# A change to a kernel

A Trainium2 kernel in raw Bass. Each change is traced through the code before it is run; then its result is given, and at the end why.

## The inputs

From the reference program:

~~~python
kernel_name = 'mk_xattn_seq_d2_seqx_r4_9bab84'
~~~

The reference program's inputs, by name, type and shape:

~~~text
x: float32 [8, 256, 256]
ctx_768: float32 [8, 77, 192]
mask_BxS2_if1: int32 [8, 77]
L0_xattn_ln1_g: float32 [4, 256]
L0_xattn_ln1_b: float32 [4, 256]
L0_xattn_w_qkv: float32 [4, 256, 3072]
L0_xattn_w_sa_o: float32 [4, 1024, 256]
L0_xattn_b_sa_o: float32 [4, 256]
L0_xattn_ln2_g: float32 [4, 256]
L0_xattn_ln2_b: float32 [4, 256]
L0_xattn_w_q: float32 [4, 256, 1024]
L0_xattn_w_kv: float32 [4, 192, 2048]
L0_xattn_w_ca_o: float32 [4, 1024, 256]
L0_xattn_b_ca_o: float32 [4, 256]
L0_xattn_ln3_g: float32 [4, 256]
L0_xattn_ln3_b: float32 [4, 256]
L0_xattn_w_ff1: float32 [4, 256, 1024]
L0_xattn_b_ff1: float32 [4, 1024]
L0_xattn_w_ff2: float32 [4, 1024, 256]
L0_xattn_b_ff2: float32 [4, 256]
L1_xattn_Wq: float32 [256, 2048]
L1_xattn_Wk: float32 [192, 2048]
L1_xattn_Wv: float32 [192, 2048]
L1_xattn_Wo: float32 [2048, 256]
L1_xattn_gamma: float32 [256]
L1_xattn_beta: float32 [256]
~~~

## The kernel

This version passes the check below. Parts that the changes do not touch are left out, as marked.

~~~python
from contextlib import ExitStack
import concourse.bass as bass
from concourse import mybir
F32 = mybir.dt.float32
F32R = mybir.dt.float32r
I32 = mybir.dt.int32
ALU = mybir.AluOpType
ACT = mybir.ActivationFunctionType
AX = mybir.AxisListType
P = 128
L = 4
B = 8
S = 256
C = 256
H = 16
D = 64
KC = 77
KP = 78
# ... lines 19 to 22 left out
NPAIR = H // 2
CH = 1024
NA_LOW, NB, NC, NA_HIGH = 4, 8, 4, 4
# ... lines 26 to 34 stand in the diff
A_V_DONE = [A_VNTH[1], A_VNTH[5], A_VNTH[9], A_VNTH[11]]
# ... lines 36 to 45 stand in the diff
        def sb(name, shape, dt=F32):
            return ctx.enter_context(nc.sbuf_tensor(name, shape, dt))
        def sem(name):
            return ctx.enter_context(nc.semaphore(name))
        w0h, w0l = sb("w0h", [P, 8 * CH], F32R), sb("w0l", [P, 8 * CH], F32R)
        w1h, w1l = sb("w1h", [P, 8 * CH], F32R), sb("w1l", [P, 8 * CH], F32R)
        staged = sb("staged", [P, CH])
        xres = sb("xres", [P, B + 1, 2, C])
        norm = sb("norm", [P, 2, C])
        htr = norm
        hTh, hTl = sb("hTh", [P, 2, S], F32R), sb("hTl", [P, 2, S], F32R)
        prob = sb("prob", [P, 2, 512])
        with nc.sbuf_tensor("landed", [P, 6 * CH], F32) as landed:
# ... lines 59 to 61 left out
        pth, ptl = sb("pth", [P, 2, 512], F32R), sb("ptl", [P, 2, 512], F32R)
        part = sb("part", [P, S])
        otr = sb("otr", [P, 2, S])
# ... lines 65 to 71 stand in the diff
        vare = sb("vare", [P, 2])
        rstd = sb("rstd", [P, 2])
        half = sb("half", [P, 2])
        ones = sb("ones", [P, 1])
# ... lines 76 to 81 left out
        sc = [ctx.enter_context(nc.psum_tensor(f"sc{i}", [P, 512], F32)) for i in range(2)]
        pt = [ctx.enter_context(nc.psum_tensor(f"pt{i}", [P, 512], F32)) for i in range(2)]
        pv = [ctx.enter_context(nc.psum_tensor(f"pv{i}", [P, 512], F32)) for i in range(2)]
        pj = ctx.enter_context(nc.psum_tensor("pj", [P, 512], F32))
        po = ctx.enter_context(nc.psum_tensor("po", [P, 512], F32))
        def f(ap):
# ... lines 88 to 93 stand in the diff
        setup_g = sem("setup_g")
        setup_v = sem("setup_v")
        met = sem("met")
        ln_st = sem("ln_st")
        ln_mv = sem("ln_mv")
        ln_ve = sem("ln_ve")
        ln_rs = sem("ln_rs")
# ... lines 101 to 106 left out
        v_full = sem("v_full")
        v_hi = sem("v_hi")
        v_free = sem("v_free")
        zeroed = sem("zeroed")
        ctx_in = sem("ctx_in")
        ctx_b = sem("ctx_b")
# ... lines 113 to 128 left out
        b_sc = sem("b_sc")
# ... lines 130 to 174 left out
        out_done = sem("out_done")
# ... lines 176 to 180 left out
        def barrier(eng, k):
            eng.drain().then_inc(met, 1)
            eng.wait_ge(met, 4 * k)
# ... lines 184 to 186 left out
            pe.matmul(o, wh, ml, start=False, stop=False, skip_group_check=lint)
            return pe.matmul(o, wl, mh, start=False, stop=stop, skip_group_check=lint)
# ... lines 189 to 211 stand in the diff
            return xres[:, bass.ds(b, 1), :, :].rearrange("p o q c -> p (o q) c")
        def ln_stats(dve, b, n):
            for q in range(2):
                last = dve.bn_stats(stats[:, q, :], xs(b)[:, q, :])
            last.then_inc(ln_st, 1)
            dve.wait_ge(ln_st, n + 1)
            dve.memset(pace[:, :], 0.0)
            for q in range(2):
                last = dve.bn_aggr(mv[:, q, :], stats[:, q, :])
            last.then_inc(ln_mv, 1)
        def ln_rstd(pool, n):
            pool.wait_ge(ln_mv, n + 1)
            pool.tensor_tensor(vare[:, :], mv[:, :, 1], eps[:, :].to_broadcast([P, 2]), ALU.add).then_inc(ln_ve, 1)
            pool.wait_ge(ln_ve, n + 1)
            pool.tensor_tensor(rstd[:, :], vare[:, :], half[:, :], ALU.pow).then_inc(ln_rs, 1)
        def ln_apply(dve, b, n):
            dve.wait_ge(ln_rs, n + 1)
            dve.wait_ge(ln_hT, n + GIVEN)
            for q in range(2):
                last = dve.tensor_scalar(norm[:, q, :], xs(b)[:, q, :], mv[:, q, 0:1], rstd[:, q:q + 1],
                                         ALU.subtract, ALU.mult)
            last.then_inc(ln_nm, 1)
        def ln_turn(pe, use, n, bank=pj, full=pj_full, free=pj_free):
            pe.wait_ge(ln_nm, n + 1)
            pe.wait_ge(free, use - 1 + GIVEN)
            for c in range(2):
                for q in range(2):
                    last = pe.transpose(bank[:, c * S + q * P:c * S + (q + 1) * P],
                                        norm[:, q, c * P:(c + 1) * P], ident[:, :])
# ... lines 241 to 250 stand in the diff
            act.activation(hTh[:, :, :], htr[:, :, :], ACT.Copy).then_inc(hi, 1)
# ... lines 252 to 270 stand in the diff
            else:
                hi, lo = (w[:, bass.ds(dst + half_ * 512, 512)] for w in reg)
            pool.tensor_tensor(hi, src, ones[:, :].to_broadcast([P, 512]), ALU.mult).then_inc(w_hi, 1)
            pool.wait_ge(w_hi, n * 2 + half_ + 1)
            last = pool.tensor_tensor(lo, src, f(hi), ALU.subtract)
            if half_:
                last.then_inc(w_lo, 1)
        def a_qk_pe(pe, i, use, ln):
            pe.wait_ge(pj_free, use - 1 + GIVEN)
            pe.wait_ge(ln_hT, ln + GIVEN)
            at = QK_AT[i // 2] + (i % 2) * 512
            for qk in range(2):
                for c in range(2):
                    w = at + qk * 256 + c * P
                    last = mm3(pe, pj[:, qk * S:(qk + 1) * S], cols(W0, w, w + P),
                               (hTh[:, c, :], hTl[:, c, :]), c == 0, c == 1)
            last.then_inc(pj_full, 1)
# ... lines 288 to 290 left out
        def a_qk_dve(dve, i, use):
            dve.wait_ge(pj_hi, use)
            dve.tensor_tensor(qkl[:, i % 2, :], pj[:, :], f(qkh[:, i % 2, :]), ALU.subtract).then_inc(pj_free, 1)
        vb = pv[1]
        def a_v_pe(pe, v, use, ln):
            i, tile = v
            pe.wait_ge(v_free, use - 1 + GIVEN)
            pe.wait_ge(ln_hT, ln + GIVEN)
            for kt in ((0, 1) if tile is None else (tile,)):
                for c in range(2):
                    w = V_AT[i] + c * 256
                    last = mm3(pe, vb[:, kt * 256:(kt + 1) * 256],
                               (hTh[:, c, kt * P:(kt + 1) * P], hTl[:, c, kt * P:(kt + 1) * P]),
                               cols(W0, w, w + 256), c == 0, c == 1)
            last.then_inc(v_full, 1)
# ... lines 306 to 312 left out
        def a_v_act(act, v, use):
            hi, lo, src = v_parts(v)
            act.wait_ge(v_full, use)
            act.activation(hi, src, ACT.Copy).then_inc(v_hi, 1)
        def a_v_dve(dve, v, use):
            hi, lo, src = v_parts(v)
            dve.wait_ge(v_hi, use)
            dve.tensor_tensor(lo, src, f(hi), ALU.subtract).then_inc(v_free, 1)
        def a_slot_pe(pe, a, h, mode):
# ... lines 322 to 333 left out
            if new:
                p, j = h // 2, h % 2
                pe.wait_ge(pj_free, a.uses + p + GIVEN)
# ... lines 337 to 345 left out
            if old(3) and (new or h - 3 < 0):
# ... lines 347 to 349 left out
                pe.wait_ge(v_free, a.vuses + A_V_DONE[hh // 4] - (A_VUSES if h < 3 else 0) + GIVEN)
                if old(4):
                    pe.wait_ge(a_ot, N(4))
                for kt in range(2):
                    v = vhl[:, (hh // 4) % 2, kt, hh % 4, :]
                    pe.matmul(pv[0][:, 0:S], v, pth[:, m, kt * S:(kt + 1) * S], start=kt == 0, stop=False)
# ... lines 356 to 362 stand in the diff
                p = ((h - 7) // 2) % NPAIR
                pe.wait_ge(a_ol, a.pairs + (h - 7) // 2 + 1)
                if p == 0 and mode != "first":
                    pe.wait_ge(a_xr, a.t)
                for q in range(2):
                    qs = slice(q * P, (q + 1) * P)
                    w = O_AT + p * 256
# ... lines 370 to 376 stand in the diff
        def a_slot_act(act, a, h, mode):
            new, old = mode != "tail", (lambda k: h - k >= 0 or mode != "first")
# ... lines 379 to 385 left out
            if old(3) and (new or h - 3 < 0):
# ... lines 387 to 390 left out
                src, dst = (slice(D, P), slice(0, D)) if j == 0 else (slice(0, D), slice(D, P))
                act.activation(part[dst, :], pv[0][src, 0:S], ACT.Copy).then_inc(a_pc, 1)
            if new:
# ... lines 394 to 397 left out
                for q in range(2):
                    last = act.activation(prob[:, m, q * S:(q + 1) * S], sc[m][:, q * S:(q + 1) * S], ACT.Exp,
# ... lines 400 to 410 stand in the diff
                if h == A_LN + 1:
                    ln_hi(act, a.vuses + A_VNTH[A_LN], v_free, v_hi)
        def a_slot_dve(dve, a, h, mode, b):
# ... lines 414 to 416 left out
            if old(1) and (new or h - 1 < 0):
# ... lines 418 to 426 stand in the diff
            if new and h == A_LN + 2:
                ln_lo(dve, a.vuses + A_VNTH[A_LN], v_hi)
            if h == 6 and mode != "first":
                residual(dve, a_op, a.pairs, a_xr, b - 1, a.biases)
            if new:
# ... lines 432 to 434 left out
                dve.wait_ge(a_mx, N(0))
# ... lines 436 to 442 stand in the diff
                    .then_inc(a_pl, 1)
            if old(3) and (new or h - 3 < 0):
# ... lines 445 to 447 left out
                if j == 0 and old(7):
# ... lines 449 to 458 stand in the diff
            dve.tensor_tensor(xs(b), po[:, :].rearrange("p (q c) -> p q c", q=2), xs(b), ALU.add)\
                .then_inc(done, 1)
        def add_bias(pool, b, st):
            bias = brow[:, st:st + 1, :].to_broadcast([P, 2, C])
            pool.tensor_tensor(xs(b), xs(b), bias, ALU.add).then_inc(xb, 1)
# ... lines 464 to 470 left out
        def a_slot_pool(pool, a, h, mode, b, l):
            new, old = mode != "tail", (lambda k: h - k >= 0 or mode != "first")
            N = lambda k: a.heads + (h - k) + 1
            if old(1) and (new or h - 1 < 0):
                v = prob[:, (h - 1) % 2, :].rearrange("p (q k) -> p q k", q=2)
                pool.wait_ge(a_rc, N(1))
                pool.tensor_tensor(v, v, rsum[:, (h - 1) % 2, 0:2].unsqueeze(2).to_broadcast([P, 2, S]),
                                   ALU.mult).then_inc(a_nm, 1)
# ... lines 479 to 485 left out
            if new and h == 8:
                ln_rstd(pool, a.lns + 1)
# ... lines 488 to 493 stand in the diff
        kbk = vhl[:, :, 1, :, :].rearrange("p m h d -> p m (h d)")
# ... lines 495 to 500 left out
        def b_qk_pe(pe, i, use, ln, ctx_b):
            pe.wait_ge(pj_free, use - 1 + GIVEN)
            pe.wait_ge(ln_hT, ln + GIVEN)
            for c in range(2):
                w = BQ + i * 256 + c * P
                mm3(pe, pj[:, 0:S], cols(W1, w, w + P), (hTh[:, c, :], hTl[:, c, :]), c == 0, c == 1)
            for e in range(2):
                w = BK + i * 256 + e * P
                last = mm3(pe, pj[:, S:S + KP], cols(W1, w, w + P),
                           (ctxs(cTh, e, ctx_b, KP), ctxs(cTl, e, ctx_b, KP)), e == 0, e == 1)
            last.then_inc(pj_full, 1)
        def b_qk_act(act, i, use):
            act.wait_ge(pj_full, use)
            m = i % 2
            act.activation(qkh[:, m, 0:S], pj[:, 0:S], ACT.Copy)
            for j in range(2):
                r = slice(D * j, D * j + D)
                last = act.activation(kbk[r, m, j * KP:(j + 1) * KP], pj[r, S:S + KP], ACT.Copy)
            last.then_inc(pj_hi, 1)
        def b_qk_dve(dve, i, use):
            dve.wait_ge(pj_hi, use)
            m = i % 2
            dve.tensor_tensor(qkl[:, m, 0:S], pj[:, 0:S], f(qkh[:, m, 0:S]), ALU.subtract)
            for j in range(2):
                r = slice(D * j, D * j + D)
                last = dve.tensor_tensor(kbk[r, m, 2 * KP + j * KP:2 * KP + (j + 1) * KP],
                                         pj[r, S:S + KP], f(kbk[r, m, j * KP:(j + 1) * KP]), ALU.subtract)
            last.then_inc(pj_free, 1)
# ... lines 529 to 535 left out
        def b_v_act(act, i, use):
            act.wait_ge(v_full, use)
            act.activation(vhl[0:KC, i % 2, 0, :, 0:D], vb[0:KC, 0:256].rearrange("p (h d) -> p h d", h=4),
                           ACT.Copy).then_inc(v_hi, 1)
        def b_v_dve(dve, i, use):
            dve.wait_ge(v_hi, use)
            dve.tensor_tensor(vhl[0:KC, i % 2, 0, :, D:2 * D],
                              vb[0:KC, 0:256].rearrange("p (h d) -> p h d", h=4),
                              f(vhl[0:KC, i % 2, 0, :, 0:D]), ALU.subtract).then_inc(v_free, 1)
        def b_slot_pe(pe, a, p, mode, b):
# ... lines 546 to 557 left out
            if new:
                m = p % 2
                pe.wait_ge(pj_free, a.uses + p + GIVEN)
                if old(2):
                    pe.wait_ge(b_ex, N(2))
                for q in range(2):
                    qs = slice(q * P, (q + 1) * P)
                    last = mm3(pe, sc[m][:, q * 2 * KP:(q + 1) * 2 * KP], (qkh[:, m, qs], qkl[:, m, qs]),
# ... lines 566 to 572 stand in the diff
                pe.wait_ge(b_pl, N(3))
                pe.wait_ge(v_free, a.vuses + B_V_OF[pp // 2] - (B_VUSES if p < 3 else 0) + GIVEN)
# ... lines 575 to 582 left out
            if new and p % 2 == 0:
                if p == 0:
                    pe.wait_ge(ctx_b, a.contexts + 1)
# ... lines 586 to 599 left out
        def b_slot_act(act, a, p, mode):
            new, old = mode != "tail", (lambda k: p - k >= 0 or mode != "first")
            N = lambda k: a.pairs + (p - k) + 1
            if old(2) and (new or p - 2 < 0):
# ... lines 604 to 607 left out
                act.activation(pth[0:KC, m, :], pt[m][0:KC, :], ACT.Copy).then_inc(b_ph, 1)
            if new:
# ... lines 610 to 613 left out
                for k in range(4):
                    q, j = k // 2, k % 2
                    last = act.activation(prob[:, m, k * KC:(k + 1) * KC],
                                          sc[m][:, q * 2 * KP + j * KP:q * 2 * KP + j * KP + KC], ACT.Exp,
# ... lines 618 to 626 stand in the diff
                act.wait_ge(b_pv, N(3))
                if old(4):
                    act.wait_ge(b_ot, a.pairs2 + (p - 4) * 2 + 2)
                for j in range(2):
                    src, dst = (slice(D, P), slice(0, D)) if j == 0 else (slice(0, D), slice(D, P))
# ... lines 632 to 637 left out
        def b_slot_dve(dve, a, p, mode, b):
# ... lines 639 to 655 left out
            if new:
                dve.wait_ge(b_sc, N(0))
# ... lines 658 to 660 left out
                dve.tensor_scalar(nbias[:, m, :], nmax[:, m, :], SCALE, None, ALU.mult).then_inc(b_nb, 1)
# ... lines 662 to 665 left out
            if new:
# ... lines 667 to 680 stand in the diff
            dve.wait_ge(free, value)
            for src, dst in ((cTh, cbh), (cTl, cbl)):
                last = dve.tensor_copy(dst, f(src[:, :, b * KP:(b + 1) * KP]) if isinstance(b, int)
                                       else f(src[:, :, bass.ds(b * KP, KP)]))
            last.then_inc(ctx_b, 1)
        def b_slot_pool(pool, a, p, mode, b, l):
# ... lines 687 to 702 left out
            if new and p == 5:
                pool.wait_ge(ln_nm, a.lns + 1)
                add_bias(pool, b, 1)
        g_raw = [prob[:, 0, 0:S], prob[:, 0, S:2 * S], prob[:, 1, 0:S], prob[:, 1, S:2 * S]]
        g_hi = [pth[:, i // 2, (i % 2) * S:(i % 2 + 1) * S] for i in range(4)]
        g_lo = [ptl[:, i // 2, (i % 2) * S:(i % 2 + 1) * S] for i in range(4)]
        f1 = [sc[0], sc[1], pt[0], pt[1]]
        def c_slot_pe(pe, a, m, mode):
# ... lines 711 to 726 left out
            if new:
                pe.wait_ge(ln_hT, a.lns + 1 + GIVEN)
# ... lines 729 to 735 left out
            if projects and m > 0:
# ... lines 737 to 742 stand in the diff
            if m == 7:
# ... lines 744 to 750 stand in the diff
            N = lambda k: a.pairs + (m - k) + 1
            if m == 3 and mode != "first":
                residual(dve, c_f2, a.pairs, c_xr, b - 1, a.biases)
            if new:
# ... lines 755 to 757 left out
                if m >= 4 or mode != "first":
# ... lines 759 to 769 stand in the diff
                ln_rstd(pool, a.lns + 1)
            pool.wait_ge(c_gh, N(0))
            pool.tensor_tensor(g_lo[m % 4], g_raw[m % 4], f(g_hi[m % 4]), ALU.subtract).then_inc(c_gw, 1)
            if m == 5:
                pool.wait_ge(ln_nm, a.lns + 1)
                add_bias(pool, b, 2)
        def run(eng, stage, l, bar, pre, slot, slots, tails):
            def at(b):
                return At(eng, l, b, stage)
            a = at(0)
# ... lines 780 to 789 stand in the diff
            barrier(eng, bar)
        ctx_raw0 = prob[:, :, :].rearrange("p m n -> p (m n)")[:, 0:CW]
# ... lines 792 to 796 left out
        MB = brow[:, :, :].rearrange("p m n -> p (m n)")[:, 0:B * KC]
# ... lines 798 to 809 left out
        def final_sync(sp):
            for i in range(12):
                if i == 0:
                    sp.wait_ge(met, 4 * (END - 1))
                if i == 4:
                    sp.wait_ge(w_lo, NSTREAM)
# ... lines 816 to 859 left out
        def final_pe(pe):
# ... lines 861 to 897 left out
            def slot(t, b4, k, mode):
# ... lines 899 to 913 left out
                if old(1) and (new or k < 1):
# ... lines 915 to 918 left out
                    for h in range(4):
                        last = pe.transpose(pt[m][0:KC, h * P:(h + 1) * P],
                                            prob[:, m, h * KC:(h + 1) * KC], ident[:, :])
# ... lines 922 to 928 stand in the diff
                        m = [w[:, 4096 + k * 1024:4096 + (k + 1) * 1024].rearrange("p (h e c) -> p h e c", h=2, e=2)
# ... lines 930 to 950 left out
        def final_act(act):
# ... lines 952 to 969 left out
            def slot(t, b4, k, mode):
                new, old = mode != "tail", (lambda j: k - j >= 0 or mode != "first")
                N = lambda j: t * 4 + (k - j) + 1
                if old(1) and (new or k < 1):
                    m = (k - 1) % 2
                    act.wait_ge(f_tp, N(1))
                    if old(3):
                        act.wait_ge(f_op, N(3))
                    act.activation(pth[0:KC, m, :], pt[m][0:KC, :], ACT.Copy).then_inc(f_ph, 1)
                if not new:
                    return
                if k == 3:
                    act.wait_ge(f_sc, N(0))
                    x_hi(t + 1)
                m = k % 2
                act.wait_ge(f_nb, N(0))
                for h in range(4):
                    v = prob[:, m, h * KC:(h + 1) * KC]
                    last = act.activation(v, v, ACT.Exp, bias=nbias[:, m, h:h + 1], scale=SCALE_F,
                                          accum_out=psums[:, m, h:h + 1])
                last.then_inc(f_ex, 1)
                act.wait_ge(fv_ab, N(0))
                if mode != "first" or t:
                    act.wait_ge(f_op, t * 4 - (2 if k < 2 else 0))
                act.activation(vo_dst(k)[0], pv[k % 2][0:KC, :], ACT.Copy).then_inc(fv_ah, 1)
            halves(act, before, slot)
        def final_dve(dve):
# ... lines 997 to 1021 left out
            def slot(t, b4, k, mode):
                new, old = mode != "tail", (lambda j: k - j >= 0 or mode != "first")
                N = lambda j: t * 4 + (k - j) + 1
                if old(1) and (new or k < 1):
# ... lines 1026 to 1029 left out
                    hi, lo = vo_dst((k - 1) % 4)
# ... lines 1031 to 1040 left out
                if new:
# ... lines 1042 to 1046 left out
                    bias = MB[:, span(t * KC, KC)].unsqueeze(1).to_broadcast([P, 4, KC])
                    dve.tensor_tensor(v, sc[m][:, 0:KOH].rearrange("p (h k) -> p h k", h=4)[:, :, 0:KC],
                                      bias, ALU.add).then_inc(f_mb, 1)
# ... lines 1050 to 1064 left out
                if k == 2 and mode != "first":
# ... lines 1066 to 1070 left out
                    dve.wait_ge(f_st, t)
                    dve.memset(pace[:, :], 0.0)
# ... lines 1073 to 1086 stand in the diff
                                                        GB[:, 1, :], ALU.mult, ALU.add)
                    last.then_inc(f_y, 1)
            halves(dve, before, slot)
        def final_pool(pool):
            def slot(t, b4, k, mode):
                new, old = mode != "tail", (lambda j: k - j >= 0 or mode != "first")
                if old(1) and (new or k < 1):
                    m = (k - 1) % 2
                    v = prob[:, m, 0:PAIRC].rearrange("p (h k) -> p h k", h=4)
                    pool.wait_ge(f_rc, t * 4 + k)
# ... lines 1097 to 1113 stand in the diff
            final_sync(sp)
        def layers(eng, body):
            with eng.Fori(0, L) as l:
# ... lines 1117 to 1166 stand in the diff
        @block.vector
        def _(dve):
            dve.sem_inc(pj_free, GIVEN)
# ... lines 1170 to 1206 stand in the diff
        @block.gpsimd
        def _(pool):
            pool.memset(ident[:, :], 0.0).then_inc(setup_g, 1)
# ... lines 1210 to 1215 stand in the diff
            last.then_inc(setup_g, 1)
            pool.wait_ge(setup_g, 3)
# ... lines 1218 to 1232 stand in the diff
def _chunks(v):
    import numpy as np
# ... lines 1235 to 1239 left out
    def a_chunks(l):
        w = v["L0_xattn_w_qkv"][l]
        q, k, vv = w[:, 0:1024], w[:, 1024:2048], w[:, 2048:3072]
        qk = np.stack([tiles(q, 128), tiles(k, 128)], axis=0).transpose(1, 3, 0, 2, 4)
        vg = tiles(vv, 256).transpose(0, 2, 1, 3)
        o = tiles(v["L0_xattn_w_sa_o"][l], 256)
        o = o.reshape(128, 2, 1024)
# ... lines 1247 to 1253 stand in the diff
        q = tiles(v["L0_xattn_w_q"][l], 128).transpose(0, 2, 1, 3).reshape(128, 2, 1024)
# ... lines 1255 to 1276 left out
def kernel(**inputs):
    import numpy as np
    import concourse.bacc as bacc
# ... lines 1280 to 1292 stand in the diff
        "par": par, "rows": rows, "rows_f": np.stack([v["L1_xattn_gamma"], v["L1_xattn_beta"]]),
# ... lines 1294 to 1302 left out
~~~

## The check

Each version is built for the chip and then run in the instruction-level simulator with its race detector on. The run must end, and the outputs must be finite and agree with the reference within bounds. A version can fail by a data race, a semaphore race, a deadlock, NaN or inf, wrong values, a read of memory that it has not written, or a refusal by the build. The simulator fills memory that was never written with NaN and refuses most reads of bytes that still belong to an earlier tile.

## Change 1, to the kernel above

~~~diff
--- before.py
+++ after.py
@@ -26,9 +26,9 @@
 PER_LAYER = NA_LOW + NB + NC + NA_HIGH
 NSTREAM = NA_HIGH + L * PER_LAYER
 NCHUNK = NSTREAM + 12
-CW = (B + 1) * KP
-QK_USES = 1 + NPAIR * B
-LAYER_USES = 2 * QK_USES + B + 1
+CW = B * KP
+QK_USES = NPAIR * B
+LAYER_USES = 2 * QK_USES + B
 A_V = {1: (0, 1), 3: (1, 0), 5: (1, 1), 7: (2, 0), 9: (2, 1), 11: (3, None), 15: (0, 0)}
 A_LN = 12
 A_VNTH = {h: n + 1 for n, h in enumerate(sorted([*A_V, A_LN]))}
@@ -36,10 +36,10 @@
 A_VUSES = 8
 B_VUSES = 5
 B_V_OF = [1, 2, 3, 5]
-LAYER_VUSES = 2 + A_VUSES * B + 1 + B_VUSES * B
+LAYER_VUSES = (A_VUSES + B_VUSES) * B
 O_AT = 0
-QK_AT = [4 * CH, 5 * CH, 6 * CH, 2 * CH]
-V_AT = [7 * CH, 7 * CH + 512, 3 * CH, 3 * CH + 512]
+QK_AT = [4 * CH, 6 * CH, 7 * CH, 2 * CH]
+V_AT = [5 * CH, 5 * CH + 512, 3 * CH, 3 * CH + 512]
 LOW_ORDER = [0, 3, 2, 1]
 def build(nc, x, ctx_t, mask, wts, par, rows, rows_f, out):
     with ExitStack() as ctx:
@@ -65,7 +65,8 @@
         oth, otl = sb("oth", [P, 2, S], F32R), sb("otl", [P, 2, S], F32R)
         cTh, cTl = sb("cTh", [P, 2, CW], F32R), sb("cTl", [P, 2, CW], F32R)
         brow = sb("brow", [P, 3, C])
-        pk = sb("pk", [P, 20])
+        pk = sb("pk", [P, 16])
+        pn = sb("pn", [P, 4])
         ident = sb("ident", [P, P])
         stats = sb("stats", [P, 2, 6])
         mv = sb("mv", [P, 2, 2])
@@ -88,6 +89,9 @@
             return ap.bitcast(F32)
         x_in = sem("x_in")
         par_in = sem("par_in")
+        pn_in = sem("pn_in")
+        x_rest = sem("x_rest")
+        first_in = [sem(f"first_in{i}") for i in range(2)]
         stg_in = sem("stg_in")
         w_hi = sem("w_hi")
         w_lo = sem("w_lo")
@@ -189,23 +193,27 @@
         def cols(pair, a, b):
             return pair[0][:, a:b], pair[1][:, a:b]
         W0, W1 = (w0h, w0l), (w1h, w1l)
+        def following(b, mode):
+            return 0 if mode == "last" else b + 1
         class At:
             def __init__(self, eng, l, b, ln_stage):
                 keep = (lambda v: v if isinstance(v, int) else eng.snap(v))
-                self.b = b
+                self.b, self.l = b, l
                 self.t = keep(l * B + b)
                 self.heads = keep(self.t * H)
                 self.pairs = keep(self.t * NPAIR)
-                base, each = ((1, NPAIR), (QK_USES + 1, NPAIR), (2 * QK_USES + 1, 1))[ln_stage]
+                base, each = ((1, NPAIR), (QK_USES + 1, NPAIR), (2 * QK_USES, 1))[ln_stage]
                 self.uses = keep(l * LAYER_USES + b * each + base)
-                self.lns = keep(l * 27 + b + ln_stage * 9)
+                self.lns = keep(l * 24 + b + ln_stage * 8)
                 self.biases = keep(l * 24 + 8 * ln_stage + b)
                 if ln_stage == 0:
                     self.vuses = keep(l * LAYER_VUSES + b * A_VUSES + 2)
                 if ln_stage == 1:
                     self.pairs2 = keep(self.t * H)
-                    self.vuses = keep(l * LAYER_VUSES + 2 + A_VUSES * B + b * B_VUSES + 1)
-                    self.contexts = keep(l * (B + 1) + b)
+                    self.vuses = keep(l * LAYER_VUSES + A_VUSES * B + b * B_VUSES + 1)
+                    self.contexts = keep(l * B + b)
+                if ln_stage == 2:
+                    self.vuses = keep(l * LAYER_VUSES + LAYER_VUSES + 2)
         def xs(b):
             if isinstance(b, int):
                 return xres[:, b, :, :]
@@ -241,10 +249,10 @@
             last.then_inc(full, 1)
         def ln_raw(dve, st, use, bank=pj, full=pj_full, free=pj_free):
             dve.wait_ge(full, use)
+            gb = pk[:, (st - 1) * 4:st * 4] if st else pn[:, :]
             for c in range(2):
-                g, bb = st * 4 + c, st * 4 + 2 + c
-                last = dve.tensor_scalar(htr[:, c, :], bank[:, c * S:(c + 1) * S], pk[:, g:g + 1],
-                                         pk[:, bb:bb + 1], ALU.mult, ALU.add)
+                last = dve.tensor_scalar(htr[:, c, :], bank[:, c * S:(c + 1) * S], gb[:, c:c + 1],
+                                         gb[:, 2 + c:3 + c], ALU.mult, ALU.add)
             last.then_inc(free, 1)
         def ln_hi(act, use, free=pj_free, hi=pj_hi):
             act.wait_ge(free, use + GIVEN)
@@ -252,19 +260,19 @@
         def ln_lo(dve, use, hi=pj_hi):
             dve.wait_ge(hi, use)
             dve.tensor_tensor(hTl[:, :, :], htr[:, :, :], f(hTh[:, :, :]), ALU.subtract).then_inc(ln_hT, 1)
-        def split_chunk(pool, reg, dst, k):
-            pool.wait_ge(stg_in, k * 16)
-            if isinstance(dst, int):
-                hi, lo = reg[0][:, dst:dst + CH], reg[1][:, dst:dst + CH]
+        def split_first(eng, k, src, into):
+            eng.wait_ge(*into)
+            hi, lo = cols(W0, (4 + k) * CH, (5 + k) * CH)
+            if k < 2:
+                eng.tensor_copy(hi, src).then_inc(w_hi, 2)
             else:
-                hi, lo = reg[0][:, bass.ds(dst, CH)], reg[1][:, bass.ds(dst, CH)]
-            pool.tensor_tensor(hi, staged[:, :], ones[:, :].to_broadcast([P, CH]), ALU.mult).then_inc(w_hi, 2)
-            pool.wait_ge(w_hi, 2 * k)
-            pool.tensor_tensor(lo, staged[:, :], f(hi), ALU.subtract).then_inc(w_lo, 1)
+                eng.tensor_tensor(hi, src, ones[:, :].to_broadcast([P, CH]), ALU.mult).then_inc(w_hi, 2)
+            eng.wait_ge(w_hi, 2 * k + 2)
+            eng.tensor_tensor(lo, src, f(hi), ALU.subtract).then_inc(w_lo, 1)
         def split_half(pool, reg, dst, before, i):
             n, half_ = before + i // 2, i % 2
             if half_ == 0:
-                pool.wait_ge(stg_in, (n + 1) * 16)
+                pool.wait_ge(stg_in, (n - 1) * 16)
             src = staged[:, half_ * 512:(half_ + 1) * 512]
             if isinstance(dst, int):
                 hi, lo = (w[:, dst + half_ * 512:dst + half_ * 512 + 512] for w in reg)
@@ -356,7 +364,7 @@
                     last = pe.matmul(pv[0][:, 0:S], v, ptl[:, m, kt * S:(kt + 1) * S], start=False,
                                      stop=kt == 1)
                 last.then_inc(a_pv, 1)
-            if new and h % 2 == 0:
+            if new and h % 2 == 0 and not (h == 14 and mode == "last"):
                 p = h // 2
                 a_qk_pe(pe, (p + 1) % NPAIR, a.uses + p + 1, a.lns + (2 if h == 14 else 1))
             if h % 2 == 1 and old(7) and (new or h - 7 < 0):
@@ -370,7 +378,10 @@
                     last = mm3(pe, po[:, q * C:(q + 1) * C], (oth[:, p % 2, qs], otl[:, p % 2, qs]),
                                cols(W0, w, w + 256), p == 0 and q == 0, p == NPAIR - 1, lint=True)
                 last.then_inc(a_op, 1)
-            if new and h in A_V:
+            if mode == "last" and h == 15:
+                pe.wait_ge(w_lo, a.l * PER_LAYER + NA_HIGH + NA_LOW + 3)
+                b_qk_pe(pe, 0, a.uses + NPAIR, a.lns + 2, 0)
+            elif new and h in A_V:
                 a_v_pe(pe, A_V[h], a.vuses + A_VNTH[h], a.lns + (2 if h == 15 else 1))
             if new and h == A_LN:
                 ln_turn(pe, a.vuses + A_VNTH[h], a.lns + 1, vb, v_full, v_free)
@@ -400,11 +411,11 @@
                                           bias=nbias[:, m, q:q + 1], scale=SCALE,
                                           accum_out=psums[:, m, q:q + 1])
                 last.then_inc(a_ex, 1)
-                if h % 2 == 0:
+                if h % 2 == 0 and not (h == 14 and mode == "last"):
                     if h >= 1 or mode != "first":
                         act.wait_ge(a_sc, a.heads + h)
                     a_qk_act(act, (h // 2 + 1) % NPAIR, a.uses + h // 2 + 1)
-                if h in A_V:
+                if h in A_V and not (h == 15 and mode == "last"):
                     if h > 3 or mode != "first":
                         act.wait_ge(a_pv, a.heads + h - 3)
                     a_v_act(act, A_V[h], a.vuses + A_VNTH[h])
@@ -418,9 +429,9 @@
                 n = (h - 1) % 2
                 dve.wait_ge(a_ex, N(1))
                 dve.reciprocal(rsum[:, n, 0:2], psums[:, n, 0:2]).then_inc(a_rc, 1)
-            if h == 0:
+            if new and h == 0:
                 a_v_dve(dve, A_V[15], a.vuses)
-            if new and h % 2 == 1:
+            if new and h % 2 == 1 and not (h == 15 and mode == "last"):
                 a_qk_dve(dve, ((h + 1) // 2) % NPAIR, a.uses + (h + 1) // 2)
             if new and h - 1 in A_V:
                 a_v_dve(dve, A_V[h - 1], a.vuses + A_VNTH[h - 1])
@@ -436,7 +447,7 @@
                 dve.tensor_scalar(nbias[:, m, 0:2], nmax[:, m, 0:2], SCALE, None, ALU.mult)\
                     .then_inc(a_nb, 1)
             if new and h == A_LN + 1:
-                ln_raw(dve, 0, a.vuses + A_VNTH[A_LN], vb, v_full, v_free)
+                ln_raw(dve, 1 if mode == "last" else 0, a.vuses + A_VNTH[A_LN], vb, v_full, v_free)
             if old(2) and (new or h - 2 < 0):
                 dve.wait_ge(a_ph, N(2))
                 dve.tensor_tensor(ptl[:, m, :], pt[m][:, :], f(pth[:, m, :]), ALU.subtract)\
@@ -449,10 +460,13 @@
                     dve.wait_ge(a_ol, a.pairs + (h - 3) // 2 - 1)
                 r = slice(D * j, D * j + D)
                 dve.tensor_tensor(otr[r, p % 2, :], pv[0][r, 0:S], part[r, :], ALU.add).then_inc(a_ot, 1)
+            if mode == "first" and h == 7:
+                dve.wait_ge(x_rest, 16)
+                dve.wait_ge(par_in, a.l * 32 + 32)
             if new and h == 7:
-                ln_stats(dve, b + 1, a.lns + 1)
+                ln_stats(dve, following(b, mode), a.lns + 1)
             if new and h == 9:
-                ln_apply(dve, b + 1, a.lns + 1)
+                ln_apply(dve, following(b, mode), a.lns + 1)
         def residual(dve, full, count, done, b, xbs):
             dve.wait_ge(full, count)
             dve.wait_ge(xb, xbs)
@@ -488,6 +502,8 @@
             if new and h in (10, 12):
                 split_half(pool, W1, b * CH, l * PER_LAYER + b + NA_HIGH + NA_LOW, h // 12)
             if new and h == 14:
+                if mode == "first":
+                    pool.wait_ge(par_in, a.l * 32 + 32)
                 pool.wait_ge(ln_nm, a.lns + 1)
                 add_bias(pool, b, 0)
         BQ, BK, BV, BO = 0, 2 * CH, 4 * CH, 6 * CH
@@ -566,7 +582,8 @@
                                (kbk[:, m, 0:2 * KP], kbk[:, m, 2 * KP:4 * KP]), True, True)
                 last.then_inc(b_sc, 1)
                 nxt = p == 7
-                b_qk_pe(pe, (p + 1) % NPAIR, a.uses + p + 1, a.lns + (2 if nxt else 1), b + 1 if nxt else b)
+                if not (nxt and mode == "last"):
+                    b_qk_pe(pe, (p + 1) % NPAIR, a.uses + p + 1, a.lns + (2 if nxt else 1), b + 1 if nxt else b)
             if old(3) and (new or p - 3 < 0):
                 pp = (p - 3) % NPAIR
                 m = pp % 2
@@ -618,9 +635,10 @@
                                           bias=nbias[:, m, k:k + 1], scale=SCALE,
                                           accum_out=psums[:, m, k:k + 1])
                 last.then_inc(b_ex, 1)
-                if p >= 1 or mode != "first":
-                    act.wait_ge(b_sc, a.pairs + p)
-                b_qk_act(act, (p + 1) % NPAIR, a.uses + p + 1)
+                if not (p == 7 and mode == "last"):
+                    if p >= 1 or mode != "first":
+                        act.wait_ge(b_sc, a.pairs + p)
+                    b_qk_act(act, (p + 1) % NPAIR, a.uses + p + 1)
                 if p == 6:
                     ln_hi(act, a.vuses + 4, v_free, v_hi)
             if old(3) and (new or p - 3 < 0):
@@ -667,14 +685,15 @@
                 if p % 2 == 1:
                     b_v_dve(dve, p // 2, a.vuses + B_V_OF[p // 2])
                 if p == 1:
-                    ln_stats(dve, b + 1, a.lns + 1)
+                    ln_stats(dve, following(b, mode), a.lns + 1)
                 if p == 3:
-                    ln_apply(dve, b + 1, a.lns + 1)
+                    ln_apply(dve, following(b, mode), a.lns + 1)
                 if p == 6:
-                    ln_raw(dve, 1, a.vuses + 4, vb, v_full, v_free)
-                if p == 7:
+                    ln_raw(dve, 2 if mode == "last" else 1, a.vuses + 4, vb, v_full, v_free)
+                if p == 7 and mode != "last":
                     context_to_fixed(dve, b + 1, v_free, a.vuses + B_VUSES + GIVEN)
-                b_qk_dve(dve, (p + 1) % NPAIR, a.uses + p + 1)
+                if not (p == 7 and mode == "last"):
+                    b_qk_dve(dve, (p + 1) % NPAIR, a.uses + p + 1)
                 if p == 6:
                     ln_lo(dve, a.vuses + 4, v_hi)
         def context_to_fixed(dve, b, free, value):
@@ -737,6 +756,10 @@
                 project()
             if new and m == 4:
                 ln_turn(pe, a.uses + 1, a.lns + 1)
+            if mode == "tail" and m == 0:
+                a_qk_pe(pe, 0, a.uses + 1, a.lns + 1)
+            if mode == "tail" and m == 1:
+                a_v_pe(pe, A_V[15], a.vuses, a.lns + 1)
         def c_slot_act(act, a, m, mode):
             N = lambda k: a.pairs + (m - k) + 1
             act.wait_ge(c_f1, N(0))
@@ -744,7 +767,7 @@
                 ln_hi(act, a.uses + 1)
             if m >= 4 or mode != "first":
                 act.wait_ge(c_gw, N(4))
-            act.activation(g_raw[m % 4], f1[m % 4][:, 0:S], ACT.Gelu, bias=pk[:, 12 + m:13 + m])\
+            act.activation(g_raw[m % 4], f1[m % 4][:, 0:S], ACT.Gelu, bias=pk[:, 8 + m:9 + m])\
                 .then_inc(c_gl, 1)
         def c_slot_dve(dve, a, m, mode, b):
             new = mode != "tail"
@@ -759,11 +782,13 @@
                     dve.wait_ge(c_f2, N(4))
                 dve.tensor_copy(g_hi[m % 4], g_raw[m % 4]).then_inc(c_gh, 1)
                 if m == 1:
-                    ln_stats(dve, b + 1, a.lns + 1)
+                    ln_stats(dve, following(b, mode), a.lns + 1)
                 if m == 2:
-                    ln_apply(dve, b + 1, a.lns + 1)
+                    ln_apply(dve, following(b, mode), a.lns + 1)
                 if m == 5:
-                    ln_raw(dve, 2, a.uses + 1)
+                    if mode == "last":
+                        dve.wait_ge(pn_in, a.l * 16 + 32)
+                    ln_raw(dve, 0 if mode == "last" else 2, a.uses + 1)
         def c_slot_pool(pool, a, m, mode, b):
             N = lambda k: a.pairs + (m - k) + 1
             if m == 2:
@@ -780,10 +805,13 @@
             pre(a)
             for i in range(slots):
                 slot(a, i, "first", 0)
-            with eng.Fori(1, B) as b:
+            with eng.Fori(1, B - 1) as b:
                 a = at(b)
                 for i in range(slots):
                     slot(a, i, "steady", b)
+            a = at(B - 1)
+            for i in range(slots):
+                slot(a, i, "last", B - 1)
             a = at(B)
             for i in range(tails):
                 slot(a, i, "tail", B)
@@ -922,7 +950,7 @@
                     last.then_inc(f_tp, 1)
                 if new:
                     if k == 0:
-                        pe.wait_ge(ctx_b, t + L * (B + 1) + 1)
+                        pe.wait_ge(ctx_b, t + L * B + 1)
                     if old(2):
                         pe.wait_ge(fv_al, N(2))
                     for e in range(2):
@@ -1073,14 +1101,14 @@
                     for q in range(2):
                         last = dve.bn_aggr(mv[:, q, :], stats[:, q, :])
                     last.then_inc(ln_mv, 1)
-                    dve.wait_ge(ln_mv, t + 27 * L)
+                    dve.wait_ge(ln_mv, t + 24 * L)
                     dve.wait_ge(out_done, t * 16)
                     for q in range(2):
                         last = dve.scalar_tensor_tensor(yout[:, q, :], xs(t - 1)[:, q, :], mv[:, q, 0:1],
                                                         GB[:, 0, :], ALU.subtract, ALU.mult)
                     last.then_inc(f_xn, 1)
                 if k == 3 and mode != "first":
-                    dve.wait_ge(ln_rs, t + 27 * L)
+                    dve.wait_ge(ln_rs, t + 24 * L)
                     dve.wait_ge(f_xn, t)
                     for q in range(2):
                         last = dve.scalar_tensor_tensor(yout[:, q, :], yout[:, q, :], rstd[:, q:q + 1],
@@ -1097,17 +1125,21 @@
                     pool.tensor_tensor(v, v, rsum[:, m, :].unsqueeze(2).to_broadcast([P, 4, KC]), ALU.mult)\
                         .then_inc(f_nm, 1)
                 if k == 3 and mode != "first":
-                    ln_rstd(pool, t - 1 + 27 * L)
+                    ln_rstd(pool, t - 1 + 24 * L)
             halves(pool, lambda hb: None, slot)
         block = ctx.enter_context(nc.Block())
         @block.sync
         def _(sp):
             sp.sem_inc(out_done, 16)
-            sp.dma_start(xres[:, 0:B, :, :], x.rearrange("b (q p) c -> p b q c", p=P)).then_inc(x_in, 16)
+            xin = x.rearrange("b (q p) c -> p b q c", p=P)
+            sp.dma_start(xres[:, 0:1, :, :], xin[:, 0:1, :, :]).then_inc(x_in, 16)
+            sp.dma_start(staged[:, :], wts[0, :, :]).then_inc(stg_in, 16)
+            sp.dma_start(landed[:, 4 * CH:5 * CH], wts[1, :, :]).then_inc(first_in[0], 16)
             for e, raw in enumerate((ctx_raw0, ctx_raw1)):
                 sp.dma_start(raw, ctx_t[e, :, :]).then_inc(ctx_in, 16)
-            sp.dma_start(staged[:, :], wts[0, :, :]).then_inc(stg_in, 16)
-            with sp.Fori(1, NSTREAM) as k:
+            sp.dma_start(landed[:, 5 * CH:6 * CH], wts[2, :, :]).then_inc(first_in[1], 16)
+            sp.dma_start(xres[:, 1:B, :, :], xin[:, 1:B, :, :]).then_inc(x_rest, 16)
+            with sp.Fori(3, NSTREAM) as k:
                 sp.wait_ge(w_lo, k)
                 sp.dma_start(staged[:, :], wts[bass.ds(k, 1), :, :].rearrange("o p n -> p (o n)"))\
                     .then_inc(stg_in, 16)
@@ -1117,50 +1149,49 @@
                 body(l)
         @block.tensor
         def _(pe):
-            pe.wait_ge(setup_g, 4)
-            pe.wait_ge(w_lo, NA_HIGH)
+            pe.wait_ge(setup_g, 2)
+            ln_turn(pe, 1, 0, vb, v_full, v_free)
+            pe.wait_ge(w_lo, 1)
+            a_qk_pe(pe, 0, 1, 1)
+            pe.wait_ge(w_lo, 2)
+            a_v_pe(pe, A_V[15], 2, 1)
             def body(l):
-                def a_pre(a):
-                    ln_turn(pe, a.vuses - 1, a.lns, vb, v_full, v_free)
-                    a_qk_pe(pe, 0, a.uses, a.lns + 1)
-                    a_v_pe(pe, A_V[15], a.vuses, a.lns + 1)
                 def a_slot(a, h, mode, b):
                     if mode == "first":
-                        need = {7: 2, 10: 3, 15: 4}
+                        need = {2: 3, 6: 4, 7: NA_HIGH + 2, 10: NA_HIGH + 3, 15: NA_HIGH + 4}
                         if h in need:
-                            pe.wait_ge(w_lo, l * PER_LAYER + NA_HIGH + need[h])
+                            pe.wait_ge(w_lo, l * PER_LAYER + need[h])
                     a_slot_pe(pe, a, h, mode)
-                run(pe, 0, l, 3 * l + 1, a_pre, a_slot, H, 6)
-                def b_pre(a):
-                    ln_turn(pe, a.vuses, a.lns, vb, v_full, v_free)
-                    b_qk_pe(pe, 0, a.uses, a.lns + 1, 0)
-                run(pe, 1, l, 3 * l + 2, b_pre, lambda a, p, mode, b: b_slot_pe(pe, a, p, mode, b), NPAIR, 5)
-                run(pe, 2, l, 3 * l + 3, lambda a: ln_turn(pe, a.uses, a.lns),
+                run(pe, 0, l, 3 * l + 1, lambda a: None, a_slot, H, 6)
+                run(pe, 1, l, 3 * l + 2, lambda a: None, lambda a, p, mode, b: b_slot_pe(pe, a, p, mode, b), NPAIR, 5)
+                run(pe, 2, l, 3 * l + 3, lambda a: None,
                     lambda a, m, mode, b: c_slot_pe(pe, a, m, mode), 8, 3)
             layers(pe, body)
             final_pe(pe)
         @block.scalar
         def _(act):
             def params(l):
-                act.dma_start(pk[:, :], par[bass.ds(l, 1), :, :].rearrange("o p n -> p (o n)"))\
+                act.dma_start(pk[:, :], par[bass.ds(l, 1), :, 4:20].rearrange("o p n -> p (o n)"))\
                     .then_inc(par_in, 16)
                 act.dma_start(brow[:, :, :], rows[bass.ds(l, 1), :, :].rearrange("o r c -> (o r c)")
                               .partition_broadcast(P).rearrange("p (r c) -> p r c", r=3))\
                     .then_inc(par_in, 16)
+            act.dma_start(pn[:, :], par[0, :, 0:4]).then_inc(pn_in, 16)
+            ln_hi(act, 1, v_free, v_hi)
             act.wait_ge(setup_g, 4)
             def body(l):
                 params(l)
                 def pre_a(a):
-                    ln_hi(act, a.vuses - 1, v_free, v_hi)
                     a_qk_act(act, 0, a.uses)
                     a_v_act(act, A_V[15], a.vuses)
                 run(act, 0, l, 3 * l + 1, pre_a, lambda a, h, mode, b: a_slot_act(act, a, h, mode), H, 3)
                 def pre_b(a):
-                    ln_hi(act, a.vuses, v_free, v_hi)
+                    act.dma_start(pn[:, :], par[bass.ds(l + 1, 1), :, 0:4].rearrange("o p n -> p (o n)"))\
+                        .then_inc(pn_in, 16)
                     act.wait_ge(zeroed, l + 1)
                     b_qk_act(act, 0, a.uses)
                 run(act, 1, l, 3 * l + 2, pre_b, lambda a, p, mode, b: b_slot_act(act, a, p, mode), NPAIR, 3)
-                run(act, 2, l, 3 * l + 3, lambda a: ln_hi(act, a.uses),
+                run(act, 2, l, 3 * l + 3, lambda a: None,
                     lambda a, m, mode, b: c_slot_act(act, a, m, mode), 8, 0)
             layers(act, body)
             final_act(act)
@@ -1170,37 +1201,29 @@
             dve.sem_inc(v_free, GIVEN)
             dve.sem_inc(ln_hT, GIVEN)
             dve.memset(half[:, :], -0.5).then_inc(setup_v, 1)
-            dve.memset(xres[:, B, :, :], 0.0).then_inc(setup_v, 1)
             dve.memset(ones[:, :], 1.0).then_inc(setup_v, 1)
             dve.memset(eps[:, :], EPS).then_inc(setup_v, 1)
             dve.wait_ge(x_in, 16)
-            dve.wait_ge(setup_v, 4)
+            dve.wait_ge(setup_v, 3)
+            ln_stats(dve, 0, 0)
+            split_first(dve, 0, staged[:, :], (stg_in, 16))
+            ln_apply(dve, 0, 0)
+            dve.wait_ge(pn_in, 16)
+            ln_raw(dve, 0, 1, vb, v_full, v_free)
+            ln_lo(dve, 1, v_hi)
+            split_first(dve, 1, landed[:, 4 * CH:5 * CH], (first_in[0], 16))
             def body(l):
                 def pre_a(a):
-                    ln_stats(dve, 0, a.lns)
-                    ln_apply(dve, 0, a.lns)
-                    dve.wait_ge(par_in, (l + 1) * 32)
-                    ln_raw(dve, 0, a.vuses - 1, vb, v_full, v_free)
-                    ln_lo(dve, a.vuses - 1, v_hi)
                     a_qk_dve(dve, 0, a.uses)
                 run(dve, 0, l, 3 * l + 1, pre_a,
                     lambda a, h, mode, b: a_slot_dve(dve, a, h, mode, b), H, 7)
                 def pre_b(a):
                     dve.memset(f(vhl[:, :, 1, :, :]), 0.0).then_inc(zeroed, 1)
-                    ln_stats(dve, 0, a.lns)
                     context_to_fixed(dve, 0, setup_g, 4)
-                    ln_apply(dve, 0, a.lns)
-                    ln_raw(dve, 1, a.vuses, vb, v_full, v_free)
-                    ln_lo(dve, a.vuses, v_hi)
                     b_qk_dve(dve, 0, a.uses)
                 run(dve, 1, l, 3 * l + 2, pre_b,
                     lambda a, p, mode, b: b_slot_dve(dve, a, p, mode, b), NPAIR, 6)
-                def pre_c(a):
-                    ln_stats(dve, 0, a.lns)
-                    ln_apply(dve, 0, a.lns)
-                    ln_raw(dve, 2, a.uses)
-                    ln_lo(dve, a.uses)
-                run(dve, 2, l, 3 * l + 3, pre_c,
+                run(dve, 2, l, 3 * l + 3, lambda a: None,
                     lambda a, m, mode, b: c_slot_dve(dve, a, m, mode, b), 8, 4)
             layers(dve, body)
             final_dve(dve)
@@ -1210,6 +1233,7 @@
             pool.wait_ge(setup_g, 1)
             pool.affine_select(out=ident[:, :], in_=ident[:, :], compare_op=ALU.not_equal, fill=1.0, base=0,
                                pattern=[[-1, P]], channel_multiplier=1).then_inc(setup_g, 1)
+            ln_rstd(pool, 0)
             pool.wait_ge(ctx_in, 32)
             for e, raw in enumerate((ctx_raw0, ctx_raw1)):
                 last = pool.tensor_scalar(cTh[:, e, :], raw, 1.0, 1.0, ALU.mult, ALU.mult)
@@ -1218,15 +1242,15 @@
             for e, raw in enumerate((ctx_raw0, ctx_raw1)):
                 last = pool.tensor_tensor(cTl[:, e, :], raw, f(cTh[:, e, :]), ALU.subtract)
             last.then_inc(setup_g, 1)
-            pool.wait_ge(setup_v, 4)
-            for i in range(NA_HIGH):
-                split_chunk(pool, W0, (4 + i) * CH, i + 1)
+            pool.wait_ge(w_lo, 2)
+            split_first(pool, 2, landed[:, 5 * CH:6 * CH], (first_in[1], 16))
+            split_first(pool, 3, staged[:, :], (stg_in, 32))
             def body(l):
-                run(pool, 0, l, 3 * l + 1, lambda a: ln_rstd(pool, a.lns),
+                run(pool, 0, l, 3 * l + 1, lambda a: None,
                     lambda a, h, mode, b: a_slot_pool(pool, a, h, mode, b, l), H, 4)
-                run(pool, 1, l, 3 * l + 2, lambda a: ln_rstd(pool, a.lns),
+                run(pool, 1, l, 3 * l + 2, lambda a: None,
                     lambda a, p, mode, b: b_slot_pool(pool, a, p, mode, b, l), NPAIR, 4)
-                run(pool, 2, l, 3 * l + 3, lambda a: ln_rstd(pool, a.lns),
+                run(pool, 2, l, 3 * l + 3, lambda a: None,
                     lambda a, m, mode, b: c_slot_pool(pool, a, m, mode, b), 8, 0)
             layers(pool, body)
             final_pool(pool)
@@ -1247,7 +1271,7 @@
         qk = qk.reshape(128, 4, 1024)
         vg = vg.reshape(128, 2, 1024)
         low = [o[:, 0], vg[:, 1], qk[:, 3], o[:, 1]]
-        high = [qk[:, 0], qk[:, 1], qk[:, 2], vg[:, 0]]
+        high = [qk[:, 0], vg[:, 0], qk[:, 1], qk[:, 2]]
         return low, high
     def b_chunks(l):
         w = v["L0_xattn_w_kv"][l]
@@ -1280,13 +1304,14 @@
     from concourse.bass_utils import run_bass_kernel_spmd
     v = {k: np.asarray(a) for k, a in inputs.items()}
     n = lambda name: v["L0_xattn_" + name]
-    ctx_t = np.zeros((2, 128, B + 1, KP), v["ctx_768"].dtype)
+    ctx_t = np.zeros((2, 128, B, KP), v["ctx_768"].dtype)
     c = v["ctx_768"].transpose(2, 0, 1)
-    ctx_t[0, :, :B, :KC] = c[0:128]
-    ctx_t[1, 0:64, :B, :KC] = c[128:192]
+    ctx_t[0, :, :, :KC] = c[0:128]
+    ctx_t[1, 0:64, :, :KC] = c[128:192]
     column = lambda a: a.reshape(L, -1, 128).transpose(0, 2, 1)
     par = np.concatenate([column(n(m)) for i in (1, 2, 3) for m in (f"ln{i}_g", f"ln{i}_b")]
                          + [column(n("b_ff1"))], axis=2)
+    par = np.concatenate([par, par[:1]])
     rows = np.stack([n("b_sa_o"), n("b_ca_o"), n("b_ff2")], axis=1)
     arrays = {
         "x": v["x"], "ctx_t": ctx_t.reshape(2, 128, CW), "mask": v["mask_BxS2_if1"], "wts": _chunks(v),
~~~

### Trace

1. Hunks in order.
- Constants: CW 702→624, QK_USES 65→64, LAYER_USES 139→136, LAYER_VUSES 107→104; QK_AT and V_AT swap chunk places in W0.
- `pk` becomes 16 columns and `pn` [P, 4] is new. New semaphores are pn_in, x_rest, first_in[0..1].
- `At`: bases of uses, lns (27→24 per layer, 9→8 per stage), vuses and contexts.
- `ln_raw` takes columns from pn or pk. `split_first` replaces `split_chunk`; `split_half` waits for stg_in at (n-1)*16.
- Stage A, B and C slots gain mode "last", which prepares batch 0 of the next stage.
- `run` peels batch 7. The final stage changes 27 * L to 24 * L and B + 1 to B.
- Prologues of all five engines are rewritten; the host side reorders chunks and appends a row to par.

2. Weight stream. Chunk 0 goes to staged (stg_in 16), chunks 1 and 2 to landed under first_in, chunk 3 to staged (stg_in 32). For n = 3, `(n - 1) * 16` is 32; for n = 8 it is 112, which is the sixth chunk through 3, 4, 5, 6, 7, 8 plus the one for chunk 0, so 7 × 16. It agrees. Each split_first adds 2 to w_hi and waits for 2k+2: 2, 4 on Vector, 6, 8 on Pool. Pool starts after `pool.wait_ge(w_lo, 2)`, so the two engines' increments are ordered. The first streamed DMA, k = 3, waits for w_lo 3, after staged was read for k = 0.

3. Do landed columns 4*CH to 6*CH clash with other users? Which tensors lie over them depends on lines 59 to 61, left out. If they lie over pth and ptl, the first writes follow a_nm, which Pool issues after its splits, and PE has waited for w_lo 2. No clash is shown by the printed lines.

4. pj uses, layer 0. The prologue is use 1. Batch 0 makes 2 to 9; batch 7 has a.uses 57 and makes 58 to 64 for p = 0..6; h = 15 runs b_qk_pe at 57 + 8 = 65. Stage B base is 64 + 1 = 65. Its last is 121 + 7 = 128. Stage C starts at 128, so ln_turn uses 129 to 136, and the tail calls a_qk_pe with 137 = 136 + 1, the next layer's a.uses. These counts meet.

5. v uses. Prologue: LN is 1 and a_v is 2. Batch 7 has vuses 58 and makes 59 to 65, with h = 15 left out. Stage B base is 65, with B_V_OF 1, 2, 3, 5 and LN at 4, ending at 105. The stage C tail calls a_v_pe with a.vuses = 104 + 2 = 106, waiting for 105. This also meets.

6. Parameters. pn is loaded in the prologue and Vector waits for pn_in 16. The reload in pre_b follows the stage A barrier, after the last pn read of stage A (b = 6, h = 13; the last batch takes pk). Vector waits for a.l * 16 + 32 before reading the new row. Row l + 1 reaches 4, and par has five rows. Gelu bias 12+m becomes 8+m with the four columns removed. Vector and Pool wait for par_in l*32+32. In stage C, ACT reads pk after barriers that follow Vector's wait.

7. x. Vector waits for x_in before batch 0 and for x_rest at h = 7 of the first batch, before ln_stats of batch 1. Pool's add_bias(0) waits for ln_nm, so nothing touches later batches early. b_qk_pe at the end of stage A waits for w_lo l*20+11, which covers chunks 8, 9, 10, as its Q and K columns need.

8. LN counts. Old: each stage ran one LN in pre_a, pre_b or pre_c plus eight in slots, 9 × 3 = 27 per layer, indices 0 to 107. After the layers ln_mv stood at 27L = 108. The final stage's first LN at t = 1 raised it to 109, and its wait was `t + 27 * L` = 109.

9. New: the prologue runs `ln_stats(dve, 0, 0)`, index 0. Stage A batch b runs index a.lns + 1 = l*24 + b + 1; the stages together give 1 to 24 in layer 0. Is the last one skipped in layer 3? In stage C, `if m == 1: ln_stats(dve, following(b, mode), a.lns + 1)` lies under `if new:`, and the layer loop body is the same for every l. With l = 3, b = 7 the index is 72 + 23 + 1 = 96. So after four layers ln_mv, ln_ve and ln_rs each stand at 97, that is 24L + 1.

10. The final waits: `dve.wait_ge(ln_mv, t + 24 * L)` at t = 1 is 97. That is already met before the final bn_aggr, which makes 98. Pool's `ln_rstd(pool, t - 1 + 24 * L)` is n = 96, so it waits for ln_mv 97 and ln_ve 97, both met beforehand. `dve.wait_ge(ln_rs, t + 24 * L)` is 97, also met. Every one of these waits is one short, for every t.

11. Could another wait order the accesses? At t = 1, k = 3, Pool waits for f_rc t*4+k = 7, which probably follows Vector's bn_aggr of slot 2 (its line is left out). That could shelter the read of mv. Nothing printed shelters rstd: Vector then waits for ln_rs 97, f_xn, which it increments itself, and reads `rstd[:, q:q + 1]`, while Pool's pow writes rstd and raises ln_rs to 98. The write and the read are unordered. In the tail, t = 8, Pool skips the f_rc block at k = 3, so its ln_mv wait of 104 (97 + 7 already there) leaves the read of mv open too.

12. Within one engine the same gap appears: Pool reads vare with ln_ve already at its value, and Vector reads mv straight after bn_aggr. The Trainium skill's Vector engine page states that the pipeline drain does not make a same-engine read-after-write safe without a semaphore. mv is a per-partition scalar there, the very case measured as stale.

13. Could the values stay right by luck? A stale rstd belongs to the earlier LN, so numbers would be off as well, but the race detector sees the unordered pair during the run, before any comparison. No deadlock follows, because the waits are too low instead of too high.

14. Weighing: the layer transitions balance, while the final LN waits are short by the prologue's LN. This is met on every schedule. The forecast is a data race in the final stage on rstd, mv or vare between Vector and Pool; wrong values are the second possibility.

Verdict before the run: it fails with a data race (chance of passing: 4 in 100).

### Result

The version failed with a data race.

~~~text
RaceCondition: Single-core race (core 0)
READ(mv) without proper synchronization with prior op WRITE(mv) which is DVE instruction #6970, but this READ is only synchronized with DVE instructions through #6968.
Prior Instruction I-9261 : DVE BNStatsAggregate out=[dt.float32@mv_set:[[4, 128], [1, 2]]] in=[dt.float32@stats_set:[[12, 128], [1, 6]]] 
Current Instruction I-9269 : DVE TensorScalarPtr wait:S[out_done]>=R[DVE_tmp_9266] out=[dt.float32@otr_set:[[512, 128], [1, 256]]] in=[dt.float32@xres_set:R[DVE_tmp_9236][[4608, 128], [1, 256]], dt.float32@mv_set:[[4, 128], [1, 1]], dt.float32@xres_set+4096:[[4608, 128], [1, 256]]] op0=AluOpType.subtract reverse0=False op1=AluOpType.mult reverse1=False apply_transpose=False is_tensor_scalar_addr=False is_scalar_tensor_tensor=True is_tensor_tensor_scan=False negate_second_output=False 
~~~

## Trying a fix

Steps 9, 10 and 12 found it: `ln_mv` enters the final stage at 97, so `t + 24 * L` is satisfied early. I-9269 reads `mv` while I-9261, DVE #6970, is uncovered; synchronization reaches #6968. All three final waits need the prologue's LN added.

~~~diff
--- before.py
+++ after.py
@@ -1102,5 +1102,5 @@
                         last = dve.bn_aggr(mv[:, q, :], stats[:, q, :])
                     last.then_inc(ln_mv, 1)
-                    dve.wait_ge(ln_mv, t + 24 * L)
+                    dve.wait_ge(ln_mv, t + 24 * L + 1)
                     dve.wait_ge(out_done, t * 16)
                     for q in range(2):
@@ -1109,5 +1109,5 @@
                     last.then_inc(f_xn, 1)
                 if k == 3 and mode != "first":
-                    dve.wait_ge(ln_rs, t + 24 * L)
+                    dve.wait_ge(ln_rs, t + 24 * L + 1)
                     dve.wait_ge(f_xn, t)
                     for q in range(2):
@@ -1126,5 +1126,5 @@
                         .then_inc(f_nm, 1)
                 if k == 3 and mode != "first":
-                    ln_rstd(pool, t - 1 + 24 * L)
+                    ln_rstd(pool, t + 24 * L)
             halves(pool, lambda hb: None, slot)
         block = ctx.enter_context(nc.Block())
~~~

At t = 1 the final `bn_aggr` raises `ln_mv` from 97 to 98, and both Vector and Pool now wait for 98. Pool's add and pow raise `ln_ve` and `ln_rs` to 98, the counts now awaited; at t = 8 all reach 105, so no wait exceeds its supply. The remaining risk is a left-out final line whose count still rests on the old streams or uses, which the race could have hidden. A pass is likely. Chance of passing: 88 in 100.

The patched version passed the check.

The pass confirms that the three patched lines together remove the reported race and that no other failure was left behind it under the check; it was not run on a chip. No run tested the `ln_rs` or `ln_rstd` line alone, so only their counts speak for them. The patch cures the fault, since each wait now asks for the newest LayerNorm. It keeps the whole change and gives up no intended overlap.

## Why change 1 failed

The rule is that a wait for at least a count orders a read after its write only if the count cannot be reached without an increment that comes after that write is done; the check holds two instructions of one engine to it as well. Before the change, 27 LayerNorms per layer left 108, and the final wait for 109 needed the new `bn_aggr`.

The Trainium skill's Vector engine page agrees that a same-engine read needs more than the drain, though it also says that one intervening Vector op removed the staleness. Here the second `bn_aggr` or the first read lies between each write and its read, so the `mv` pair may survive a chip. The short `ln_rs` wait could do harm: in the printed lines nothing orders Pool's write of `rstd` with Vector's read, so an earlier batch's value may be used (not run).

The trace in hindsight. The forecast of a data race was right, and steps 8 to 10 decided it. Step 12 names the pair reported. False: step 12, "the very case measured as stale"; one Vector op lies between each write and its read, and the page says one such op removed the staleness. Step 14, "between Vector and Pool": the reported pair is Vector with Vector. The `rstd` and `vare` faults of steps 10 to 12 were not reported; the patched version raises the waits for them too, so no run shows them apart. Its pass also supports the balances in steps 2 and 4 to 7. Steps 3 and 11 rested partly on left-out lines, "probably" for `f_rc` being a guess.

To carry over. When a change alters how often a semaphore is raised before a later phase, recount its total there, prologue included, and test every later absolute wait against it. A wait one too low is met by the increment before and does not by itself order the newest one.
